# A change to a kernel

A Trainium2 kernel in Tile for eight cores. Each change is traced through the code before it is run; then its result is given, and at the end why.

## The inputs

From the reference program:

~~~python
kernel_name = 'mk_seq_postln_d1_jaxref_r2_bc0283'
_drawn_inputs = setup_float32
def setup_float32(seed: int=0):
    np.random.seed(seed)
    _w = jnp.asarray
    def _L0_attn_setup():
        import jax, jax.numpy as jnp
        import numpy as np
        import math
        HIDDEN = 512
        N_HEADS = 16
        HEAD = HIDDEN // N_HEADS
        key = jax.random.key(0)
        k1, k2, k3 = jax.random.split(key, 3)
        encodings = jax.random.normal(k1, (2, 1024, HIDDEN), dtype=jnp.float32)
        W_attn = jax.random.normal(k2, (HIDDEN, 3 * HIDDEN), dtype=jnp.float32) * 0.02
        b_attn = jnp.zeros((3 * HIDDEN,), dtype=jnp.float32)
        W_out = jax.random.normal(k3, (HIDDEN, HIDDEN), dtype=jnp.float32) * 0.02
        b_out = jnp.zeros((HIDDEN,), dtype=jnp.float32)
        return {'encodings': encodings, 'W_attn': W_attn, 'b_attn': b_attn, 'W_out': W_out, 'b_out': b_out}
    _L0_attn_in = _L0_attn_setup()
    def _L0_ffn_setup():
        import jax, jax.numpy as jnp
        import numpy as np
        CAPACITY_FACTOR = 0.5
        key = jax.random.key(0)
        ks = jax.random.split(key, 5)
        B, S, D, F = (4, 2048, 512, 2048)
        scale_in = 1.0 / np.sqrt(D)
        scale_ff = 1.0 / np.sqrt(F)
        return {'hidden_states': jax.random.normal(ks[0], (B, S, D), dtype=jnp.float32), 'w_router': jax.random.normal(ks[1], (D,), dtype=jnp.float32) * scale_in, 'W1': jax.random.normal(ks[2], (D, F), dtype=jnp.float32) * scale_in, 'b1': jnp.zeros((F,), dtype=jnp.float32), 'W2': jax.random.normal(ks[3], (F, D), dtype=jnp.float32) * scale_ff, 'b2': jnp.zeros((D,), dtype=jnp.float32)}
    _L0_ffn_in = _L0_ffn_setup()
    _d = {'L0_attn_encodings': _L0_attn_in['encodings'], 'L0_attn_W_attn': _L0_attn_in['W_attn'], 'L0_attn_b_attn': _L0_attn_in['b_attn'], 'L0_attn_W_out': _L0_attn_in['W_out'], 'L0_attn_b_out': _L0_attn_in['b_out'], 'L0_ffn_w_router': _L0_ffn_in['w_router'], 'L0_ffn_W1': _L0_ffn_in['W1'], 'L0_ffn_b1': _L0_ffn_in['b1'], 'L0_ffn_W2': _L0_ffn_in['W2'], 'L0_ffn_b2': _L0_ffn_in['b2']}
    _x0 = _d['L0_attn_encodings']
    _d['L0_attn_encodings'] = jax.random.normal(jax.random.fold_in(jax.random.key(0), 1), (8, 1024, 512), dtype=_x0.dtype)
    del _x0
    return _d
def setup_float32(seed=0):
    import zlib
    import numpy as np
    out = dict(_drawn_inputs(seed))
    spreads = {'L0_attn_b_attn': (0.0, 0.1),
     'L0_attn_b_out': (0.0, 0.1),
     'L0_ffn_b1': (0.0, 0.513),
     'L0_ffn_b2': (0.0, 0.358)}
    factors = {'L0_attn_W_attn': 2.955}
    for name, (base, spread) in spreads.items():
        noise = np.random.default_rng([zlib.crc32(name.encode()), seed]).standard_normal(out[name].shape)
        drawn = base * np.exp(spread * noise) if base else spread * noise
        out[name] = jnp.asarray(drawn.astype(out[name].dtype))
    for name, factor in factors.items():
        out[name] = (out[name] * factor).astype(out[name].dtype)
    return out
def setup_inputs():
    return {k: jnp.asarray(v).astype(jnp.bfloat16) for k, v in setup_float32(0).items()}
~~~

## The kernel

This version passes the check below. Parts that the changes do not touch are left out, as marked.

~~~python
import math
from collections import deque
from contextlib import ExitStack
from concourse import bass, mybir
from concourse.libnrt import CoreAddress, get_dma_mask_from_physical, logical_to_physical_core_id
BF = mybir.dt.bfloat16
F32 = mybir.dt.float32
F16 = mybir.dt.float16
I32 = mybir.dt.int32
U32 = mybir.dt.uint32
AF = mybir.ActivationFunctionType
ALU = mybir.AluOpType
AX = mybir.AxisListType
ENG = mybir.EngineType
P = 128
B, S, D, F = 8, 1024, 512, 2048
H, HD = 16, 32
KD = D // P
NT = S // P
CW = 256
NCH = S // CW
FT = F // P
KSEL = S // 2
NW = KSEL // P
NE = 6
SURE = KSEL - (NT - NE) * P
EPS = 1e-5
NEAR = 6
WIN = {1: [(0, 64), (64, 192), (192, 320), (320, 448)], 2: [(448, 576), (576, 704)],
       3: [(704, 832), (832, 960), (960, 1024)]}
XR = D + 4
def input_shard_spec():
    return {"L0_attn_encodings": (("core_a", "core_b", "hbm"), None, None)}
def route(arm):
    r = arm.logical % 8
    root = logical_to_physical_core_id(arm.logical - r, arm.node_id_4)
    to = CoreAddress.from_physical(root)
    return r, dict(pid=to.pnc, routing_id=to.rid,
                   dma_engine_mask=get_dma_mask_from_physical(arm.pa.phys, root))
def arrivals(arm, ranks):
    root = logical_to_physical_core_id(arm.logical, arm.node_id_4)
    return sum(get_dma_mask_from_physical(
        logical_to_physical_core_id(arm.logical + r, arm.node_id_4), root).bit_count() for r in ranks)
def kernel(tc, ins, outs):
# ... lines 45 to 53 left out
    fin = {w: nc.dram_tensor(f"fin{w}", [S, D], BF) for w in WIN}
    bas = nc.dram_tensor("bas", [S, D], BF)
    x1d = nc.dram_tensor("x1d", [S, D], BF)
    es = ExitStack()
    cst = es.enter_context(tc.sbuf_pool(name="cst", bufs=1))
    wrk = es.enter_context(tc.sbuf_pool(name="wrk", bufs=2))
    psS = es.enter_context(tc.psum_pool(name="psS", bufs=3))
    psA = es.enter_context(tc.psum_pool(name="psA", bufs=1))
    psF = es.enter_context(tc.psum_pool(name="psF", bufs=1))
    es_att = ExitStack()
    att = es_att.enter_context(tc.sbuf_pool(name="att", bufs=1))
    es_ep = ExitStack()
    ep = es_ep.enter_context(tc.sbuf_pool(name="ep", bufs=12))
    def sc(name, shape, dt):
        return cst.tile(shape, dt, name=name)
    def sa(name, shape, dt):
        return att.tile(shape, dt, name=name)
# ... lines 71 to 75 left out
    W1 = sc("W1", [P, KD, F], BF)
    W2 = sc("W2", [P, FT, D], BF)
    QK = sa("QK", [P, 2, KD, S], BF)
    V = sa("V", [P, NT, H, HD + 1], BF)
    xv = x[0].rearrange("(t p) d -> p t d", p=P)
    wav = wa[:, :].rearrange("(k p) n -> p k n", p=P)
    brow = sc("brow", [32, P], BF)
    warm = sc("warm", [P, 512], BF)
    nc.vector.memset(warm[:], 0.0)
    def load_wa(n0):
        nc.sync.dma_start(out=Wa[:, :, n0:n0 + CW], in_=wav[:, :, n0:n0 + CW])
# ... lines 87 to 103 left out
    nc.sync.dma_start(out=W1[:], in_=w1[:, :].rearrange("(k p) n -> p k n", p=P))
    nc.sync.dma_start(out=W2[:], in_=w2[:, :].rearrange("(k p) n -> p k n", p=P))
    idb = sc("idb", [P, P], BF)
    nc.vector.memset(idb[:], 1.0)
# ... lines 108 to 122 left out
    iof = wrk.tile([P, KSEL], F32, name="iof", tag="xr")
    nc.gpsimd.iota(iof[:], pattern=[[1, KSEL]], base=0, channel_multiplier=0,
                   allow_small_or_imprecise_dtypes=True)
    ioh = sc("ioh", [P, KSEL], F16)
    nc.vector.tensor_scalar(ioh[:], iof[:], -1024.0, None, ALU.add)
# ... lines 128 to 131 left out
    nc.gpsimd.iota(pidx[:, :, 0], pattern=[[1, NT]], base=0, channel_multiplier=0,
                   allow_small_or_imprecise_dtypes=True)
    nc.gpsimd.iota(pidx[:, :, 1], pattern=[[0, NT]], base=0, channel_multiplier=1,
                   allow_small_or_imprecise_dtypes=True)
    nc.vector.tensor_copy(pay[:, :, 0:2], pidx[:])
    nwsum = sc("nwsum", [P, 1], F32)
# ... lines 138 to 143 left out
    R = sc("R", [P, NT, H], F32)
    s_col = sc("s_col", [P, NT], F32)
    C = sc("C", [P, NT, CW], BF)
    cnt = sc("cnt", [P, NT], F32)
    rank = sc("rank", [P, NT], F32)
    PM = sc("PM", [P, NT, KSEL], BF)
# ... lines 150 to 154 left out
    for w in range(NW):
        info[w] = (sc(f"gate{w}", [P, 1], F32), sc(f"idx{w}", [P, 1], I32), sc(f"xs{w}", [P, D], BF),
                   sc(f"xsT{w}", [P, KD, P], BF))
    turn = [0, True]
    def bank(shape, dt, name):
        turn[0] ^= 1
        if turn[0] and turn[1]:
            return psA.tile(shape, dt, name=name, tag="a")
        return psF.tile(shape, dt, name=name, tag="f")
    def load_xT(t):
        pt = bank([P, 2, KD, P], BF, "ptx")
        for i in range(2):
            for d in range(KD):
                nc.tensor.transpose(pt[:, i, d, :], xn[:, t + i, d * P:(d + 1) * P], idb[:])
        for i in range(2):
            nc.vector.tensor_copy(xT[:, :, (t + i) * P:(t + i + 1) * P], pt[:, i, :, :])
    def qk_mm(ps, g, c0):
        for which in range(2):
            for d in range(KD):
                nc.tensor.matmul(ps[:, which * CW:(which + 1) * CW],
                                 Wa[:, d, which * D + g * P: which * D + (g + 1) * P],
                                 xT[:, d, c0:c0 + CW], start=(d == 0), stop=(d == KD - 1))
    def qk_out(ps, g, c0):
        nc.vector.tensor_tensor(QK[:, :, g, c0:c0 + CW], ps.rearrange("p (w c) -> p w c", w=2),
                                bT[:, g:g + 5:4].unsqueeze(2).to_broadcast([P, 2, CW]), ALU.add)
    def qk(g, j):
        ps = bank([P, 512], F32, "psqm")
        qk_mm(ps[:], g, j * CW)
        qk_out(ps[:], g, j * CW)
    def v_mm(ps, t):
        for d in range(KD):
            nc.tensor.matmul(ps, xT[:, d, t * P:(t + 1) * P], Wa[:, d, 2 * D:3 * D],
                             start=(d == 0), stop=(d == KD - 1))
    def vproj(t):
        ps = bank([P, 512], F32, "psv")
        v_mm(ps[:], t)
        nc.vector.tensor_copy(V[:, t, :, 0:HD], ps[:].rearrange("p (h e) -> p h e", h=H))
    scale = 1.0 / math.sqrt(HD)
    E = {}
    def score_unit(j, g, u):
        c0 = j * CW
        diag = u == j
        st = [psS.tile([P, 2, 512], F32, name=f"ps{a}", tag="s") for a in range(2)]
        for kk in range(2):
# ... lines 199 to 201 left out
            for h in range(4):
                hs = slice(HD * h, HD * (h + 1))
                nc.tensor.matmul(st[h // 2][:, h % 2, kk * CW: kk * CW + w],
                                 QK[hs, 1, g, kt * P:(kt + 1) * P], QK[hs, 0, g, c0 + q0:c0 + CW],
                                 start=True, stop=True)
        n = 384 if diag else 512
        for a in range(2):
            e = ep.tile([P, 2, 512], BF, name="e", tag="e")
            nc.scalar.activation(e[:, :, 0:n], st[a][:, :, 0:n], AF.Exp, scale=scale)
            if diag:
                m = e[:, :, :].rearrange("p h (b c) -> p h b c", c=CW)[:, :, :, 0:P]
# ... lines 213 to 215 left out
    AV = {}
    def av_group(j, g, part=None):
# ... lines 218 to 221 left out
        todo = [(u, kk, qi, h) for u in us for kk in range(2) for h in range(4) for qi in range(2)
                if not (u == j and kk == 1 and qi == 0)]
        for i, (u, kk, qi, h) in enumerate(todo):
            if part is not None and (part == 1) != (u == us[-1]):
                continue
            off = CW if (u == j and kk == 1) else kk * CW + qi * P
            nc.tensor.matmul(av[:, qi, h, :], E[j, g, u, h // 2][:, h % 2, off:off + P],
                             V[:, 2 * u + kk, 4 * g + h, :], start=(i == 0),
                             stop=(i == len(todo) - 1), skip_group_check=True)
        if part == 0:
            return
# ... lines 233 to 237 left out
    on, OT, rs, mv, sr = {}, {}, {}, {}, {}
    def o_transpose(j, g0=0, g1=KD):
        pt = bank([P, g1 - g0, 2, P], BF, "pto")
        for g in range(g0, g1):
            for qi in range(2):
                nc.tensor.transpose(pt[:, g - g0, qi, :], on[j][:, qi, g * P:(g + 1) * P], idb[:])
        nc.vector.tensor_copy(OT[j][:, g0:g1, :].rearrange("p g c -> p (g c)"),
                              pt[:].rearrange("p g q c -> p (g q c)"))
    xrs = {}
    def resid(j):
        for t in (2 * j, 2 * j + 1):
            xrs[t] = wrk.tile([P, D], F32, name="xr", tag="xr")
            nc.gpsimd.tensor_tensor(xrs[t][:], xn[:, t, :], bias[:], ALU.add)
    def out_proj(j, qi):
        if qi == 0:
            mv[j] = wrk.tile([P, 2, 2], F32, name="mv", tag="mv")
        t = 2 * j + qi
        ps = bank([P, 512], F32, "pso")
        xr = xrs[t]
        for g in range(KD):
            nc.tensor.matmul(ps[:], OT[j][:, g, qi * P:(qi + 1) * P], Wo[:, g, :],
                             start=(g == 0), stop=(g == KD - 1))
        r = wrk.tile([P, D], F32, name="r", tag="r", bufs=4)
        rs[j, qi] = r[:]
        nc.vector.tensor_tensor(r[:], ps[:], xr[:], ALU.add)
    def stats(j, qi):
        st = wrk.tile([P, 6], F32, name="st", tag="st")
        nc.vector.bn_stats(st[:], rs[j, qi])
        nc.vector.bn_aggr(mv[j][:, qi, :], st[:])
    def res_begin(ps, t):
        nc.tensor.matmul(ps, idb[:], xn[:, t, :], start=True, stop=False)
        for i in range(2):
            nc.tensor.matmul(ps, e0[:], bhl[:, i, :], start=False, stop=False)
    def res_end(j, qi, ps):
        for g in range(KD):
            nc.tensor.matmul(ps, OT[j][:, g, qi * P:(qi + 1) * P], Wo[:, g, :],
                             start=False, stop=(g == KD - 1))
        rs[j, qi] = ps
    def res_stats(j):
        mv[j] = wrk.tile([P, 2, 2], F32, name="mv", tag="mv")
        for qi in range(2):
            st = wrk.tile([P, 6], F32, name="st", tag="st")
            nc.vector.bn_stats(st[:], rs[j, qi])
            nc.vector.bn_aggr(mv[j][:, qi, :], st[:])
    def raw_mm(j, ps):
        for qi in range(2):
            t = 2 * j + qi
            for g in range(KD):
                nc.tensor.matmul(ps[:, qi, 0:3], OT[j][:, g, qi * P:(qi + 1) * P], wow3[:, g, :],
                                 start=(g == 0), stop=(g == KD - 1))
            for d in range(KD):
                nc.tensor.matmul(ps[:, qi, 3:4], xT[:, d, t * P:(t + 1) * P], bTb[:, 28 + d:29 + d],
                                 start=(d == 0), stop=(d == KD - 1))
    def raw_out(j, ps):
        sr[j] = wrk.tile([P, 2], F32, name="sr", tag="sr")
        nc.vector.reduce_sum(sr[j][:], ps[:], axis=AX.X)
    def raw_scores(j):
        ps = bank([P, 2, 4], F32, "pss")
        raw_mm(j, ps)
        raw_out(j, ps)
    last = {}
    def last_rows():
        for qi in range(2):
            res_begin(last["r"][:, qi, :], NT - 2 + qi)
        for qi in range(2):
            res_end(NCH - 1, qi, last["r"][:, qi, :])
        raw_mm(NCH - 1, last["s"])
    def keep(t0, t1, src):
        for t in range(t0, t1):
            for w in WIN:
                a, b = max(t * P, WIN[w][0][0]) - t * P, min(t * P + P, WIN[w][-1][1]) - t * P
                if a < b:
                    nc.sync.dma_start(out=fin[w][t * P + a:t * P + b, :], in_=src[a:b, t - t0, :])
        for to in (bas[:, :], out[0]):
            own.append(nc.sync.dma_start(out=to[t0 * P:t1 * P, :].rearrange("(t p) d -> p t d", p=P),
                                         in_=src[:, 0:t1 - t0, :]))
    own = []
    x1r = x1d[:, :].rearrange("(t p) d -> p t d", p=P)
    rstd_, nb_ = {}, {}
    def norm_a(j):
        mean, var = mv[j][:, :, 0], mv[j][:, :, 1]
        t1 = wrk.tile([P, 2], F32, name="t1", tag="t1")
        rstd_[j] = wrk.tile([P, 2], F32, name="rstd", tag="rstd")
        nb_[j] = wrk.tile([P, 2], F32, name="nb", tag="nb")
        nc.vector.tensor_scalar(t1[:], var, EPS, None, ALU.add)
        nc.gpsimd.tensor_tensor(rstd_[j][:], t1[:], mhalf[:], ALU.pow)
        nc.vector.scalar_tensor_tensor(nb_[j][:], mean, nwsum[:], sr[j][:], ALU.mult, ALU.add)
    def norm_s(j):
        nc.vector.scalar_tensor_tensor(s_col[:, 2 * j:2 * j + 2], nb_[j][:], cb[:], rstd_[j][:], ALU.add, ALU.mult)
    def norm_b(j, act):
        mean, var, rstd = mv[j][:, :, 0], mv[j][:, :, 1], rstd_[j]
        a = wrk.tile([P, 2], F32, name="a", tag="a")
        t2 = wrk.tile([P, 2], F32, name="t2", tag="t2")
        nm = wrk.tile([P, 2], F32, name="nm", tag="nm")
        nb1 = wrk.tile([P, 2], F32, name="nb1", tag="nb1")
        nb2 = wrk.tile([P, 2], F32, name="nb2", tag="nb2")
        base = wrk.tile([P, 2, D], BF, name="base", tag="base")
# ... lines 335 to 360 left out
    def compare(j):
        pr = bank([P, 2, P], F32, "psr")
        for qi in range(2):
            nc.tensor.transpose(pr[:, qi, :], s_col[:, 2 * j + qi:2 * j + qi + 1].to_broadcast([P, P]), idf[:])
        if j < NCH - 1:
            s2 = wrk.tile([P, 2, P], F32, name="s2", tag="s2")
            nc.vector.tensor_copy(s2[:], pr[:])
            pr = s2
        ahead[j] = pr
# ... lines 370 to 374 left out
        def both(u):
            nc.vector.tensor_scalar(C[:, u, :], prf, s_col[:, u:u + 1], None, ALU.is_le, ALU.add,
                                    accum_out=cnt[:, u:u + 1])
        def first():
            nc.vector.tensor_scalar(C[:, a, P:], pr[:, 1, :], s_col[:, a:a + 1], None, ALU.is_le, ALU.add,
                                    accum_out=cnt[:, a:a + 1])
        def own_tile(i, u):
            dd = C[:, u, i * P:(i + 1) * P]
            nc.vector.scalar_tensor_tensor(dd, pr[:, i, :], s_col[:, u:u + 1], tri[:], ALU.is_le, ALU.mult)
            nc.vector.scalar_tensor_tensor(dd, pr[:, i, :], s_col[:, u:u + 1], dd, ALU.is_lt, ALU.max)
# ... lines 385 to 387 left out
    def ranks(j):
        a, b = 2 * j, 2 * j + 1
        rp = bank([P, 2], F32, "rp")
        for i in range(2):
            us = [a + k for k in range(i + 1)] + list(range(a))
            for n, u in enumerate(us):
                nc.tensor.matmul(rp[:, i:i + 1], C[:, u, i * P:(i + 1) * P], ones[:, 0:1],
                                 start=(n == 0), stop=(n == len(us) - 1))
        if a:
            nc.vector.scalar_tensor_tensor(rank[:, 0:a], rank[:, 0:a], float(2 * P), cnt[:, 0:a],
# ... lines 398 to 400 left out
    def setup_a():
        pb = bank([P, 512], F32, "psb")
        for g in range(KD):
            nc.tensor.matmul(pb[:], bTb[:, 8 + g:9 + g].to_broadcast([P, P]), Wo[:, g, :],
                             start=(g == 0), stop=(g == KD - 1))
        nc.vector.tensor_tensor(bias[:], pb[:], bob[:], ALU.add)
    def setup_b():
        nc.vector.tensor_copy(bhl[:, 0, :], bias[:])
        nc.vector.tensor_tensor(bhl[:, 1, :], bias[:], bhl[:, 0, :], ALU.subtract)
    junk = sc("junk", [P, D], BF)
    def setup_c():
        nc.vector.reduce_sum(nwsum[:], wrb[:], axis=AX.X)
        nc.vector.tensor_scalar(nwsum[:], nwsum[:], -1.0, None, ALU.mult)
        nc.vector.scalar_tensor_tensor(junk[:], bias[:], 1.0, wrb[:], ALU.mult, ALU.mult, accum_out=cb[:])
    def setup_w(g):
        nc.vector.scalar_tensor_tensor(junk[:], Wo[:, g, :], 1.0, wrb[:], ALU.mult, ALU.mult,
                                       accum_out=wow[:, g:g + 1])
    def setup_z():
        for i in range(3):
            nc.vector.tensor_copy(wow3[:, :, i], wow[:])
            if i < 2:
                nc.vector.tensor_tensor(wow[:], wow[:], wow3[:, :, i], ALU.subtract)
    def gates(t0, t1):
        nc.scalar.activation(gt[:, t0:t1], s_col[:, t0:t1], AF.Tanh, scale=0.5)
    def pays(t0, t1):
        g = gt[:, t0:t1]
        nc.vector.tensor_scalar(g, g, 0.25, 0.25, ALU.mult, ALU.add)
        nc.vector.tensor_copy(pay[:, t0:t1, 2], g)
        nc.vector.tensor_tensor(pay[:, t0:t1, 3], g, pay[:, t0:t1, 2], ALU.subtract)
    def places(sel, n):
        pp_ = bank([P, NT], F32, "pp_")
        nc.tensor.matmul(pp_[:, 0:n], tri[:], sel[:, 0:n], start=True, stop=False)
        for t in range(n - 1):
            nc.tensor.matmul(pp_[:, t + 1:n], ones[:], sel[:, t:t + 1].to_broadcast([P, n - 1 - t]),
                             start=False, stop=(t == n - 2))
        nc.vector.scalar_tensor_tensor(place[:, 0:n], sel[:, 0:n], -1024.0, pp_[:, 0:n], ALU.mult, ALU.add)
    def certain():
        nc.vector.tensor_scalar(selr[:, 0:NE], rank[:, 0:NE], float(SURE), None, ALU.is_lt)
        places(selr, NE)
        nc.vector.tensor_scalar(selc[:, 0:NE], place[:, 0:NE], P - 1024.0, None, ALU.is_lt)
    def others():
        nc.vector.scalar_tensor_tensor(selr[:], rank[:], float(KSEL), selc[:], ALU.is_lt, ALU.subtract)
        places(selr, NT)
    def onehot(w, t0, t1):
        a = max(w - 1, 0) * P
        nc.vector.tensor_tensor(PM[:, t0:t1, w * P:(w + 1) * P],
                                ioh[:, a:a + P].unsqueeze(1).to_broadcast([P, t1 - t0, P]),
                                place[:, t0:t1].unsqueeze(2).to_broadcast([P, t1 - t0, P]), ALU.is_equal)
    def fetch(w):
        n = NT if w else NE
        gate, idx, xs, xsT = info[w]
        pp = bank([P, 4], F32, "pp")
        for t in range(n):
            nc.tensor.matmul(pp[:], PM[:, t, w * P:(w + 1) * P], pay[:, t, :], start=(t == 0), stop=(t == n - 1))
        pl = wrk.tile([P, 4], F32, name="pl", tag="pl")
        nc.vector.tensor_copy(pl[:], pp[:])
        nc.vector.scalar_tensor_tensor(pl[:, 0:1], pl[:, 0:1], float(P), pl[:, 1:2], ALU.mult, ALU.add)
        nc.vector.tensor_scalar(idx[:], pl[:, 0:1], float(S - 1), None, ALU.min)
        if w == NW - 1:
            nc.vector.tensor_scalar(last_at[:], pl[:, 0:1], -1024.0 - WIN[w][0][0], None, ALU.add)
        nc.gpsimd.indirect_dma_start(
            out=xs[:], out_offset=None, in_=x1d[:, :],
            in_offset=bass.IndirectOffsetOnAxis(ap=idx[:].bitcast(U32), axis=0))
        nc.vector.tensor_tensor(gate[:], pl[:, 2:3], pl[:, 3:4], ALU.add)
    def gather_T(w, pts):
        n = NT if w else NE
        for d in range(KD):
            pt = pts[d * len(pts) // KD]
            for t in range(n):
                nc.tensor.matmul(pt[:, d % (KD // len(pts)), :], x1b[:, t, d * P:(d + 1) * P],
                                 PM[:, t, w * P:(w + 1) * P], start=(t == 0), stop=(t == n - 1))
        m = KD // len(pts)
        for k, pt in enumerate(pts):
            nc.vector.tensor_copy(info[w][3][:, k * m:(k + 1) * m, :], pt)
    def gather_half(k):
        pt = bank([P, 2, P], F32, "ptg")
        for d in range(2):
            for t in range(NE):
                nc.tensor.matmul(pt[:, d, :], x1b[:, t, (2 * k + d) * P:(2 * k + d + 1) * P], PM[:, t, 0:P],
                                 start=(t == 0), stop=(t == NE - 1))
        nc.vector.tensor_copy(info[0][3][:, 2 * k:2 * k + 2, :], pt[:])
    def rows_T(w):
        gate, idx, xs, xsT = info[w]
        pt = bank([P, KD, P], BF, "ptg")
        for d in range(KD):
            nc.tensor.transpose(pt[:, d, :], xs[:, d * P:(d + 1) * P], idb[:])
        nc.vector.tensor_copy(xsT[:], pt[:])
# ... lines 488 to 491 left out
    qoff = sc("qoff", [P, NT], F32)
    nc.gpsimd.iota(qoff[:], pattern=[[P, NT]], base=0, channel_multiplier=0, allow_small_or_imprecise_dtypes=True)
    def guard_a():
        cl = wrk.tile([P, NT * H], F32, name="cl", tag="cl", bufs=1)
        rf = R[:].rearrange("p t h -> p (t h)")
        nc.vector.tensor_scalar(cl[:], rf, 1e-25, 1e25, ALU.max, ALU.min)
        nc.vector.scalar_tensor_tensor(cl[:], rf, 1.0, cl[:], ALU.mult, ALU.is_equal, accum_out=okn[:])
    def guard_b():
        pf = bank([1, 1], F32, "pf")
        nc.tensor.matmul(pf[:], okn[:], ones[:, 0:1], start=True, stop=True)
        nc.vector.tensor_copy(flag[:], pf[:])
    def guard():
        v = nc.values_load(flag[:], min_val=0, max_val=P * NT * H)
        with tc.If(v < P * NT * H, preferred_fallthrough_block=False):
            with tc.sbuf_pool(name="fb", bufs=1) as fb:
                exact(fb)
    def early():
        return [lambda: (gates(0, NE), certain()), lambda: onehot(0, 0, NE),
                lambda: (pays(0, NE), gather_T(0, [bank([P, KD, P], F32, "ptg")[:]])), lambda: fetch(0)]
    def exact(fb):
        onf = fb.tile([P, NT, D], BF, name="onf")
        base = fb.tile([P, NT, D], BF, name="basef")
        kpos = fb.tile([P, S], F32, name="kpos")
        nc.gpsimd.iota(kpos[:], pattern=[[1, S]], base=0, channel_multiplier=-1,
                       allow_small_or_imprecise_dtypes=True)
        mk = fb.tile([P, S], F32, name="mkf")
        qm = fb.tile([P, 4, P], BF, name="qm")
        nc.vector.memset(qm[:], 0.0)
        sm = fb.tile([P, S], F32, name="sm")
        ng = fb.tile([P, S], F32, name="ng")
        em = fb.tile([P, S], BF, name="em")
        eT = fb.tile([P, NT, P], BF, name="eT")
        oT = fb.tile([P, KD, P], BF, name="oTf")
        c1 = fb.tile([P, 8], F32, name="c1")
        st = fb.tile([P, 6], F32, name="stf")
        with tc.For_i(0, NT, 1) as t:
            td = bass.ds(t, 1)
            with tc.For_i(0, KD, 1) as g:
                for h in range(4):
                    hs = slice(HD * h, HD * (h + 1))
                    nc.vector.tensor_copy(qm[hs, h, :], QK[hs, 0, bass.ds(g, 1), bass.ds(t * P, P)])
                with tc.For_i(0, 4, 1) as h:
                    ps = psS.tile([P, 2, 512], F32, name="psx", tag="s")
                    for k in range(2):
                        nc.tensor.matmul(ps[:, k, :], qm[:, bass.ds(h, 1), :],
                                         QK[:, 1, bass.ds(g, 1), k * 512:(k + 1) * 512], start=True, stop=True)
                    nc.vector.tensor_scalar(mk[:], kpos[:], qoff[:, td], None, ALU.is_le)
                    nc.vector.tensor_tensor(sm[:], ps[:].rearrange("p a c -> p (a c)"), mk[:], ALU.mult)
# ... lines 540 to 544 left out
                    pt = psF.tile([P, NT, P], BF, name="ptx2", tag="f")
# ... lines 546 to 548 left out
                    av = psF.tile([P, HD + 1], F32, name="avx", tag="f")
# ... lines 550 to 553 left out
                    nc.vector.tensor_scalar(onf[:, td, bass.ds(g * P + h * HD, HD)], av[:, 0:HD],
                                            c1[:, 1:2], None, ALU.mult)
            pt = psF.tile([P, KD, P], BF, name="ptx3", tag="f")
            for g in range(KD):
                nc.tensor.transpose(pt[:, g, :], onf[:, td, g * P:(g + 1) * P], idb[:])
            nc.vector.tensor_copy(oT[:], pt[:])
            ps = psF.tile([P, D], F32, name="psx3", tag="f")
            for g in range(KD):
                nc.tensor.matmul(ps[:], oT[:, g, :], Wo[:, g, :], start=(g == 0), stop=(g == KD - 1))
            r = sm[:, 0:D]
            nc.vector.tensor_tensor(r, ps[:], bias[:], ALU.add)
            nc.vector.tensor_tensor(r, r, xn[:, td, :], ALU.add)
            nc.vector.bn_stats(st[:], r)
            nc.vector.bn_aggr(c1[:, 2:4], st[:])
            nc.vector.tensor_scalar(c1[:, 4:5], c1[:, 3:4], EPS, None, ALU.add)
            nc.gpsimd.tensor_tensor(c1[:, 4:5], c1[:, 4:5], mhalf[:, 0:1], ALU.pow)
            nc.vector.tensor_scalar(r, r, c1[:, 2:3], c1[:, 4:5], ALU.subtract, ALU.mult)
            nc.vector.scalar_tensor_tensor(ng[:, 0:D], r, 1.0, wrb[:], ALU.mult, ALU.mult, accum_out=s_col[:, td])
            nc.vector.tensor_copy(x1b[:, td, :], r)
            nc.vector.tensor_tensor(c1[:, 5:6], c1[:, 4:5], c1[:, 4:5], ALU.mult)
            nc.vector.tensor_scalar(c1[:, 5:6], c1[:, 5:6], c1[:, 3:4], EPS / 4, ALU.mult, ALU.add)
            nc.gpsimd.tensor_tensor(c1[:, 5:6], c1[:, 5:6], mhalf[:, 0:1], ALU.pow)
            nc.vector.tensor_scalar(base[:, td, :], r, c1[:, 5:6], None, ALU.mult)
        nc.sync.dma_start(out=x1r[:, 0:NE, :], in_=x1b[:, 0:NE, :])
        keep(0, NE, base)
        ps = psS.tile([P, NT, P], F32, name="psx4", tag="s")
        for t in range(NE):
            nc.tensor.transpose(ps[:, t, :], s_col[:, t:t + 1].to_broadcast([P, P]), idf[:])
        n = NE * P
        sr_, lt, eq = sm[:, 0:n], mk[:, 0:n], ng[:, 0:n]
        nc.vector.tensor_copy(sr_, ps[:].rearrange("p t c -> p (t c)")[:, 0:n])
        with tc.For_i(0, NE, 1) as u:
            ud = bass.ds(u, 1)
            nc.vector.tensor_scalar(lt, kpos[:, 0:n], qoff[:, ud], None, ALU.is_lt)
            nc.vector.scalar_tensor_tensor(eq, sr_, s_col[:, ud], lt, ALU.is_equal, ALU.mult, accum_out=c1[:, 6:7])
            nc.vector.tensor_scalar(eq, sr_, s_col[:, ud], None, ALU.is_gt, ALU.add, accum_out=c1[:, 7:8])
            nc.vector.tensor_tensor(rank[:, ud], c1[:, 6:7], c1[:, 7:8], ALU.add)
        for step in early():
            step()
        nc.vector.tensor_copy(on[NCH - 1][:], onf[:, NT - 2:NT, :])
        o_transpose(NCH - 1)
        last_rows()
    units = [(j, g, u) for j in range(NCH) for g in range(KD) for u in [j] + list(range(j))]
    with es, tc.manual_schedule(engines={ENG.PE, ENG.DVE, ENG.Activation}):
        wp = psF.tile([P, 512], F32, name="wp", tag="f")
        for _ in range(8):
            nc.tensor.matmul(wp[:], warm[:, 0:P], warm[:], start=True, stop=True)
        load_xT(0)
        ps0 = bank([P, 512], F32, "psqm")
        qk_mm(ps0[:], 0, 0)
        pt = psS.tile([P, 32], BF, name="ptb", tag="s")
        nc.tensor.transpose(pt[:], brow[:], idb[0:32, 0:32])
        nc.vector.tensor_copy(bT[:], pt[:])
        nc.vector.tensor_copy(bTb[:], pt[:])
        qk_out(ps0[:], 0, 0)
        for j in range(NCH):
            on[j] = att.tile([P, 2, D], BF, name="on", tag="on", bufs=NCH)
            OT[j] = att.tile([P, KD, CW], BF, name="OT", tag="OT", bufs=NCH)
        L = NCH - 1
        F1 = {
            3: [lambda: qk(1, 1)], 4: [lambda: vproj(2)], 5: [lambda: qk(2, 1)], 6: [lambda: vproj(3)],
            7: [lambda: qk(3, 1)], 8: [lambda: load_xT(4)], 9: [lambda: qk(0, 2)], 10: [lambda: qk(1, 2)],
            11: [lambda: vproj(4)], 12: [lambda: vproj(5)], 13: [setup_a], 14: [lambda: qk(2, 2)], 15: [lambda: out_proj(0, 0)],
            16: [lambda: qk(3, 2)], 17: [lambda: raw_scores(0), lambda: out_proj(0, 1)], 18: [lambda: load_xT(6)],
            19: [lambda: out_proj(1, 0), lambda: vproj(6)], 20: [lambda: qk(0, 3)], 21: [lambda: compare(0)], 22: [lambda: out_proj(1, 1)],
            23: [lambda: raw_scores(1), lambda: vproj(7)], 24: [lambda: ranks(0)], 25: [lambda: qk(1, 3)],
            26: [lambda: compare(1), lambda: out_proj(2, 0)], 27: [lambda: out_proj(2, 1)],
            28: [lambda: raw_scores(2)], 29: [lambda: qk(2, 3)], 30: [lambda: ranks(1), lambda: compare(2)], 31: [lambda: qk(3, 3)],
            34: [lambda: onehot(0, 0, NE)], 35: [lambda: gather_half(0)],
            36: [lambda: o_transpose(L, 1, 2)], 37: [lambda: gather_half(1)],
            38: [lambda: fetch(0), lambda: o_transpose(L, 2, 3)],
        }
        F2 = {
            3: [lambda: av_group(0, 0), lambda: setup_w(0)], 4: [lambda: av_group(0, 1), lambda: setup_w(1)],
            5: [lambda: av_group(0, 2), lambda: setup_w(2)], 6: [lambda: av_group(0, 3), lambda: setup_w(3)],
            7: [lambda: av_group(1, 0)], 8: [setup_z], 11: [lambda: o_transpose(0)], 13: [lambda: resid(0)],
            14: [lambda: o_transpose(1)], 15: [lambda: stats(0, 0)], 16: [setup_c], 17: [lambda: stats(0, 1), lambda: norm_a(0)],
            18: [lambda: resid(1), lambda: norm_s(0), lambda: norm_b(0, False)], 19: [setup_b], 20: [lambda: stats(1, 0)], 21: [lambda: compare_b(0, 0, 2)],
            22: [lambda: compare_b(0, 2), lambda: stats(1, 1)], 23: [lambda: norm_a(1)],
            24: [lambda: resid(2), lambda: norm_s(1), lambda: norm_b(1, False)], 25: [lambda: o_transpose(2)], 26: [lambda: compare_b(1, 0, 2)],
            27: [lambda: stats(2, 0), lambda: compare_b(1, 2)], 28: [lambda: stats(2, 1), lambda: norm_a(2)],
            29: [lambda: norm_s(2), lambda: norm_b(2, False)], 30: [lambda: compare_b(2, 0, 4)], 31: [lambda: compare_b(2, 4)],
            32: [lambda: o_transpose(L, 0, 1)], 33: [lambda: ranks(2), lambda: gates(0, NE), certain], 34: [lambda: pays(0, NE)],
        }
        qk(1, 0)
        score_unit(*units[0])
        qk(2, 0)
        score_unit(*units[1])
        qk(3, 0)
        load_xT(2)
        score_unit(*units[2])
        qk(0, 1)
        score_unit(*units[3])
        vproj(0)
        vproj(1)
        for n in range(3, len(units)):
            j, g, u = units[n]
            if n + 1 < len(units):
                score_unit(*units[n + 1])
            if n + 1 == len(units):
                last["r"] = psS.tile([P, 2, 512], F32, name="pso3", tag="s")
                av_group(j, g, 0)
                res_begin(last["r"][:, 0, :], NT - 2)
            for step in F1.get(n, []):
                step()
            if n > 7 and u == j:
                av_group(*units[n - 1][:2])
            for step in F2.get(n, []):
                step()
        av_group(L, KD - 1, 1)
        res_begin(last["r"][:, 1, :], NT - 1)
        turn[1] = False
        last["s"] = psA.tile([P, 2, 4], F32, name="pss3", tag="a")
        o_transpose(L, 3, 4)
        guard_a()
        res_end(L, 0, last["r"][:, 0, :])
        guard_b()
        res_end(L, 1, last["r"][:, 1, :])
        raw_mm(L, last["s"])
        es_ep.close()
        guard()
        nc.scalar.activation(warm[0:1, 0:1], mhalf[0:1, 0:1], AF.Gelu_apprx_tanh)
        res_stats(L)
        raw_out(L, last["s"])
        norm_a(L)
        norm_s(L)
        es_att.close()
        ffn = es.enter_context(tc.sbuf_pool(name="ffn", bufs=2))
        hT = {}
        def up(w, q):
            if q == 0:
                hT[w] = ffn.tile([P, FT, P], BF, name="hT", tag="hT")
            xsT, hp = info[w][3], psS.tile([P, 2, 512], F32, name="hp", tag="s")[:, 0, :]
            for ff in range(4):
                f = q * 4 + ff
                for d in range(KD):
                    nc.tensor.matmul(hp[:, ff * P:(ff + 1) * P], W1[:, d, f * P:(f + 1) * P], xsT[:, d, :],
                                     start=(d == 0), stop=(d == KD - 1))
            for ff in range(4):
                f = q * 4 + ff
                nc.scalar.activation(hT[w][:, f, :], hp[:, ff * P:(ff + 1) * P], AF.Gelu_apprx_tanh,
                                     bias=bT[:, 12 + f:13 + f])
        yps, yx = {}, {}
        def down(w, q0, q1):
            if q0 == 0:
                yps[w] = psA.tile([P, 512], F32, name="yp", tag="a")
            for f in range(q0 * 4, q1 * 4):
                nc.tensor.matmul(yps[w][:], hT[w][:, f, :], W2[:, f, :], start=(f == 0), stop=(f == FT - 1))
        lnv = {}
        def finish(w):
            finish_a(w)
            finish_b(w)
        def finish_a(w):
            gate, idx, xs, xsT = info[w]
            xb = ffn.tile([P, D], F32, name="xb", tag="xb")
            nc.vector.scalar_tensor_tensor(xb[:], b2b[:], gate[:], xs[:], ALU.mult, ALU.add)
            u_ = ffn.tile([P, D], F32, name="u_", tag="u_")
            nc.vector.scalar_tensor_tensor(u_[:], yps[w][:], gate[:], xb[:], ALU.mult, ALU.add)
            st = ffn.tile([P, 6], F32, name="st2", tag="st")
            mv2 = ffn.tile([P, 2], F32, name="mv2", tag="mv2")
            nc.vector.bn_stats(st[:], u_[:])
            nc.vector.bn_aggr(mv2[:], st[:])
            t1 = ffn.tile([P, 1], F32, name="t12", tag="t12")
            nc.vector.tensor_scalar(t1[:], mv2[:, 1:2], EPS / 4, None, ALU.add)
            nc.gpsimd.tensor_tensor(t1[:], t1[:], mhalf[:, 0:1], ALU.pow)
            lnv[w] = u_, mv2, t1
        def finish_b(w):
            gate, idx, xs, xsT = info[w]
            u_, mv2, t1 = lnv[w]
            yb = ffn.tile([P, XR], BF, name="yb", tag="yb")
            yx[w] = yb
            nc.vector.tensor_copy(yb[:, D:D + 2].bitcast(I32), idx[:])
            nc.vector.tensor_scalar(yb[:, D + 2:D + 4], idx[:].to_broadcast([P, 2]),
                                    float(WIN[max(w, 1)][0][0]), None, ALU.is_lt)
            nc.vector.tensor_scalar(yb[:, 0:D], u_[:], mv2[:, 0:1], t1[:], ALU.subtract, ALU.mult)
            if w == NW - 1:
                merge_b(yb)
            for arm in tc.SwitchCoreId([ENG.Pool, ENG.SP], n=128):
                r, to = route(arm)
                if r in near:
                    cc.remote_dma(landN[w][:, r - 1], yb[:], remote_sem=sem["n", w, r if w == NW - 1 else 0], **to)
                elif r in far:
                    if w > 1:
                        cc.remote_dma(landT[w][:, r - NEAR], yb[:], remote_sem=sem[w, "t"], **to)
                    for k, (a, b) in enumerate(WIN[w] if w == NW - 1 else []):
                        cc.remote_dma(land[w][k][:, r - NEAR], merged[0:b - a, k, :], remote_sem=sem[w, k], **to)
                    for v in range(max(w, 1), NW if w < NW - 1 else 0):
                        nc.gpsimd.indirect_dma_start(
                            out=fin[v][:, :], out_offset=bass.IndirectOffsetOnAxis(ap=idx[:].bitcast(U32), axis=0),
                            in_=yb[:, 0:D], in_offset=None)
                        if v > w or w == 0:
                            continue
                        for k, (a, b) in enumerate(WIN[w]):
                            cc.remote_dma(land[w][k][:, r - NEAR], fin[w][a:b, :], remote_sem=sem[w, k], **to)
                    if w == NW - 2:
                        for k, (a, b) in enumerate(WIN[NW - 1]):
                            nc.sync.dma_start(out=stay[0:b - a, k, :], in_=fin[NW - 1][a:b, :])
                else:
                    for v, ks in puts_of[w]:
                        if ks == [0]:
                            put(arm, 0, yb)
                        else:
                            near_put(arm, v, ks)
                    if w > 1:
                        cc.wait_inc(sem[w, "t"], arrivals(arm, far), acquire=[landT[w][:]])
                    if w:
                        for k, (a, b) in enumerate(WIN[w]):
                            cc.wait_inc(sem[w, k], arrivals(arm, far), acquire=[land[w][k][:]])
                            store(arm, far, out[NEAR:, a:b, :].rearrange("b p d -> p b d"), land[w][k][:])
        def near_put(arm, w, ks):
            for k in ks:
                if w == NW - 1:
                    cc.wait_inc(sem["n", w, k], arrivals(arm, [k]), acquire=[landN[w][:, k - 1]])
                elif k == near[0]:
                    cc.wait_inc(sem["n", w, 0], arrivals(arm, near), acquire=[landN[w][:]])
                put(arm, k, landN[w][:, k - 1])
        NL = len(WIN[NW - 1])
        WL = [b - a for a, b in WIN[NW - 1]]
        LO = [sum(WL[:k]) for k in range(NL + 1)]
        hit = ffn.tile([P, LO[NL] + P], BF, name="hit", bufs=1)
        free = ffn.tile([P, NL], F32, name="free", bufs=1)
        diag = ffn.tile([P, NL, P], BF, name="diag", bufs=1)
        stay = ffn.tile([P, NL, D], BF, name="stay", bufs=1)
        merged = ffn.tile([P, NL, D], BF, name="merged", bufs=1)
        pm = []
        def merge_hits():
            nc.vector.tensor_scalar(hit[:, 0:LO[NL]], ioh[:, 0:LO[NL]], last_at[:], None, ALU.is_equal)
        def merge_free():
            pc = psF.tile([P, NL], F32, name="pc", tag="f")
            for k in range(NL):
                nc.tensor.matmul(pc[:, k:k + 1], hit[:, LO[k]:LO[k] + P], ones[:, 0:1], start=True, stop=True)
            nc.vector.tensor_scalar(free[:], pc[:], -1.0, 1.0, ALU.mult, ALU.add)
            for k in range(NL):
                nc.vector.tensor_scalar(diag[:, k, :], idb[:], free[:, k:k + 1], None, ALU.mult)
        def merge_a():
            wp = psF.tile([P, 512], F32, name="wp", tag="f")
            for _ in range(6):
                nc.tensor.matmul(wp[:], warm[:, 0:P], warm[:], start=True, stop=True)
            for k, n in enumerate(WL):
                pm.append(psS.tile([P, 2, 512], F32, name="pm", tag="s")[:, 0, :])
                nc.tensor.matmul(pm[k][0:n, :], diag[0:n, k, 0:n], stay[0:n, k, :], start=True, stop=False)
        def merge_b(yb):
            for k, n in enumerate(WL):
                nc.tensor.matmul(pm[k][0:n, :], hit[:, LO[k]:LO[k + 1]], yb[:, 0:D], start=False, stop=True)
                half = D // 2 if k == NL - 1 else D * ((k + 1) % 2)
                if half:
                    nc.vector.tensor_copy(merged[0:n, k, 0:half], pm[k][0:n, 0:half])
                if half < D:
                    nc.scalar.activation(merged[0:n, k, half:D], pm[k][0:n, half:D], AF.Copy)
        puts, stores = {}, {}
        near, far = range(1, NEAR), range(NEAR, B)
        rows = deque((w, k) for w in range(NW) for k in near)
        puts_of = {}
        for w, early, after in ((0, 0, 0), (1, 5, 2), (2, 3, 4), (3, 1, len(near))):
            puts_of[w] = ([(v, [k]) for v, k in [rows.popleft() for _ in range(early)]] + [(w, [0])]
                          + [(v, [k]) for v, k in [rows.popleft() for _ in range(after)]])
        def store(arm, ranks, to, row):
            i = nc.sync.dma_start(out=to, in_=row)
            for o in puts.get(arm.logical, []):
                tc.declare_no_dep(i.ins, o.ins, reason="rows of other ranks")
            stores.setdefault(arm.logical, []).append((ranks, i))
        def put(arm, r, row):
            i = nc.gpsimd.indirect_dma_start(
                out=out[:, :, :].rearrange("b s d -> (b s) d"), element_offset=r * S * D,
                out_offset=bass.IndirectOffsetOnAxis(ap=row[:, D:D + 2].bitcast(U32), axis=0),
                in_=row[:, 0:D], in_offset=None)
            mine = puts.setdefault(arm.logical, [])
            for o in mine + (own if r else []) + [st for ranks, st in stores[arm.logical] if r not in ranks]:
                tc.declare_no_dep(i.ins, o.ins, reason="other rows")
            mine.append(i)
        def ship(ks):
            for arm in tc.SwitchCoreId([ENG.Pool, ENG.SP], n=128):
                r, to = route(arm)
                if r == 0 and ks[0] == 0:
                    cc.wait_entry_barrier(synchronizes=[landB[0][:]])
                for k in ks:
                    if r in near:
                        cc.remote_dma(landB[k][:, r - 1], bas[k * CW:(k + 1) * CW, :].rearrange("(t p) d -> p t d", p=P),
                                      remote_sem=sem["b", k], **to)
        def take(ks):
            for arm in tc.SwitchCoreId([ENG.Pool, ENG.SP], n=128):
                r, to = route(arm)
                for k in ks:
                    if r == 0:
                        cc.wait_inc(sem["b", k], arrivals(arm, near), acquire=[landB[k][:]])
                        for i in near:
                            store(arm, [i], out[i, k * CW:(k + 1) * CW, :].rearrange("(t p) d -> p t d", p=P),
                                  landB[k][:, i - 1])
        def late_rows():
            mk = ffn.tile([P, NW, B - NEAR], F32, name="mk", bufs=1)
            m1 = ffn.tile([P, 1], BF, name="m1", bufs=1)
            nc.vector.memset(mk[:], 0.0)
            for i in landT:
                nc.vector.tensor_copy(mk[:, i, :], landT[i][:, :, D + 2])
            with nc.allow_low_precision("a count of at most 24"):
                nc.vector.reduce_sum(m1[:], mk[:].rearrange("p i b -> p (i b)"), axis=AX.X)
            pf = psF.tile([1, 1], F32, name="pl8", tag="f")
            nc.tensor.matmul(pf[:], m1[:], ones[:, 0:1], start=True, stop=True)
            nc.vector.tensor_copy(late[:], pf[:])
            v = nc.values_load(late[:], min_val=0, max_val=P * (B - NEAR) * NW)
            with tc.If(v > 0, preferred_fallthrough_block=False):
                for i in landT:
                    for r in far:
                        row = landT[i][:, r - NEAR, :]
                        ix = ffn.tile([P, 1], I32, name="ix", tag="ix")
                        nc.vector.tensor_scalar(ix[:], row[:, D:D + 2].bitcast(I32), r * S, None, ALU.add)
                        nc.gpsimd.indirect_dma_start(
                            out=out[:, :, :].rearrange("b s d -> (b s) d"),
                            out_offset=bass.IndirectOffsetOnAxis(ap=ix[:].bitcast(U32), axis=0),
                            in_=row[:, 0:D], in_offset=None)
        land = {w: [ffn.tile([b - a, B - NEAR, D], BF, name=f"land{w}{k}", bufs=1)
                    for k, (a, b) in enumerate(WIN[w])] for w in WIN}
        landT = {w: ffn.tile([P, B - NEAR, XR], BF, name=f"landT{w}", bufs=1) for w in range(2, NW)}
        landN = {w: ffn.tile([P, NEAR - 1, XR], BF, name=f"landN{w}", bufs=1) for w in range(NW)}
        landB = [ffn.tile([P, NEAR - 1, 2, D], BF, name=f"landB{k}", bufs=1) for k in range(NCH)]
        late = ffn.tile([1, 1], I32, name="late", bufs=1)
        for i in landT:
            nc.vector.memset(landT[i][:, :, D:XR], 0.0)
        nc.vector.memset(stay[:], 0.0)
        nc.vector.memset(hit[:], 0.0)
        shared = [t[:] for w in land for t in land[w]] + [t[:] for t in [*landT.values(), *landN.values(), *landB]]
        keys = ([(w, k) for w in WIN for k in range(len(WIN[w]))] + [(w, "t") for w in landT] + [("b", k) for k in range(NCH)]
                + [("n", w, 0) for w in range(NW - 1)] + [("n", NW - 1, r) for r in near])
        with tc.collective(replica_groups=groups, shared_outs=shared, sems=len(keys)) as cc:
            sem = dict(zip(keys, cc.sems))
            up(0, 0)
            up(0, 1)
            compare(L)
            compare_b(L)
            up(0, 2)
            norm_b(L, True)
            up(0, 3)
            gates(NE, NT)
            down(0, 0, 2)
            ranks(L)
            down(0, 2, 3)
            others()
            down(0, 3, 4)
            ship([0, 3])
            take([0, 3, 1, 2])
            onehot(1, 0, 4)
            onehot(1, 4, NT)
            onehot(2, 0, NT)
            gather_T(1, [psF.tile([P, 2, P], F32, name="ptg", tag="f")[:],
                         psS.tile([P, 2, 512], F32, name="ptg1", tag="s")[:, 0, 0:2 * P].rearrange("p (d c) -> p d c", c=P)])
            pays(NE, NT)
            up(1, 0)
            fetch(1)
            fetch(2)
            ship([1, 2])
            up(1, 1)
            up(1, 2)
            finish_a(0)
            onehot(3, 0, NT)
            up(1, 3)
            finish_b(0)
            down(1, 0, 2)
            fetch(3)
            down(1, 2, 3)
            rows_T(2)
            down(1, 3, 4)
            up(2, 0)
            finish(1)
            for q in range(1, 4):
                up(2, q)
            rows_T(3)
            merge_hits()
            down(2, 0, 4)
            up(3, 0)
            finish(2)
            up(3, 1)
            merge_free()
            up(3, 2)
            up(3, 3)
            down(3, 0, 4)
            finish_a(3)
            merge_a()
            finish_b(3)
        late_rows()
~~~

## The check

Each version is built for the chip and then run in the instruction-level simulator with its race detector on. The run must end, and the outputs must be finite and agree with the reference within bounds. A version can fail by a data race, a semaphore race, a deadlock, NaN or inf, wrong values, a read of memory that it has not written, or a refusal by the build. The simulator fills memory that was never written with NaN and refuses most reads of bytes that still belong to an earlier tile. Tile gives a tile its slot at its first write; tiles of one tag take their slots in the order in which the code first writes them, while other ready work may be reordered; a deadlock over slots is found when the kernel is built.

## Change 1, to the kernel above

~~~diff
--- before.py
+++ after.py
@@ -696,9 +696,15 @@
         yps, yx = {}, {}
         def down(w, q0, q1):
             if q0 == 0:
-                yps[w] = psA.tile([P, 512], F32, name="yp", tag="a")
+                yps[w] = [psA.tile([P, 512], F32, name="yp", tag="a")]
             for f in range(q0 * 4, q1 * 4):
-                nc.tensor.matmul(yps[w][:], hT[w][:, f, :], W2[:, f, :], start=(f == 0), stop=(f == FT - 1))
+                nc.tensor.matmul(yps[w][0][:], hT[w][:, f, :], W2[:, f, :], start=(f == 0), stop=(f == FT - 1))
+        def down_halves(w):
+            yps[w] = [psA.tile([P, D // 2], F32, name="yp", tag="a"), psF.tile([P, D // 2], F32, name="yph", tag="f")]
+            for k, yp in enumerate(yps[w]):
+                for f in range(FT):
+                    nc.tensor.matmul(yp[:], hT[w][:, f, :], W2[:, f, k * D // 2:(k + 1) * D // 2],
+                                     start=(f == 0), stop=(f == FT - 1))
         lnv = {}
         def finish(w):
             finish_a(w)
@@ -708,10 +714,13 @@
             xb = ffn.tile([P, D], F32, name="xb", tag="xb")
             nc.vector.scalar_tensor_tensor(xb[:], b2b[:], gate[:], xs[:], ALU.mult, ALU.add)
             u_ = ffn.tile([P, D], F32, name="u_", tag="u_")
-            nc.vector.scalar_tensor_tensor(u_[:], yps[w][:], gate[:], xb[:], ALU.mult, ALU.add)
-            st = ffn.tile([P, 6], F32, name="st2", tag="st")
+            n = len(yps[w])
+            st = ffn.tile([P, n, 6], F32, name="st2", tag=f"st{n}")
             mv2 = ffn.tile([P, 2], F32, name="mv2", tag="mv2")
-            nc.vector.bn_stats(st[:], u_[:])
+            for k, yp in enumerate(yps[w]):
+                c = slice(k * D // n, (k + 1) * D // n)
+                nc.vector.scalar_tensor_tensor(u_[:, c], yp[:], gate[:], xb[:, c], ALU.mult, ALU.add)
+                nc.vector.bn_stats(st[:, k, :], u_[:, c])
             nc.vector.bn_aggr(mv2[:], st[:])
             t1 = ffn.tile([P, 1], F32, name="t12", tag="t12")
             nc.vector.tensor_scalar(t1[:], mv2[:, 1:2], EPS / 4, None, ALU.add)
@@ -733,8 +742,6 @@
                 if r in near:
                     cc.remote_dma(landN[w][:, r - 1], yb[:], remote_sem=sem["n", w, r if w == NW - 1 else 0], **to)
                 elif r in far:
-                    if w > 1:
-                        cc.remote_dma(landT[w][:, r - NEAR], yb[:], remote_sem=sem[w, "t"], **to)
                     for k, (a, b) in enumerate(WIN[w] if w == NW - 1 else []):
                         cc.remote_dma(land[w][k][:, r - NEAR], merged[0:b - a, k, :], remote_sem=sem[w, k], **to)
                     for v in range(max(w, 1), NW if w < NW - 1 else 0):
@@ -745,6 +752,8 @@
                             continue
                         for k, (a, b) in enumerate(WIN[w]):
                             cc.remote_dma(land[w][k][:, r - NEAR], fin[w][a:b, :], remote_sem=sem[w, k], **to)
+                    if w > 1:
+                        cc.remote_dma(landT[w][:, r - NEAR], yb[:], remote_sem=sem[w, "t"], **to)
                     if w == NW - 2:
                         for k, (a, b) in enumerate(WIN[NW - 1]):
                             nc.sync.dma_start(out=stay[0:b - a, k, :], in_=fin[NW - 1][a:b, :])
@@ -786,9 +795,9 @@
             for k in range(NL):
                 nc.vector.tensor_scalar(diag[:, k, :], idb[:], free[:, k:k + 1], None, ALU.mult)
         def merge_a():
-            wp = psF.tile([P, 512], F32, name="wp", tag="f")
+            wp = psS.tile([P, 2, 512], F32, name="wp", tag="s")
             for _ in range(6):
-                nc.tensor.matmul(wp[:], warm[:, 0:P], warm[:], start=True, stop=True)
+                nc.tensor.matmul(wp[:, 1, :], warm[:, 0:P], warm[:], start=True, stop=True)
             for k, n in enumerate(WL):
                 pm.append(psS.tile([P, 2, 512], F32, name="pm", tag="s")[:, 0, :])
                 nc.tensor.matmul(pm[k][0:n, :], diag[0:n, k, 0:n], stay[0:n, k, :], start=True, stop=False)
@@ -869,8 +878,9 @@
         late = ffn.tile([1, 1], I32, name="late", bufs=1)
         for i in landT:
             nc.vector.memset(landT[i][:, :, D:XR], 0.0)
-        nc.vector.memset(stay[:], 0.0)
-        nc.vector.memset(hit[:], 0.0)
+        def blank():
+            nc.vector.memset(stay[:], 0.0)
+            nc.vector.memset(hit[:], 0.0)
         shared = [t[:] for w in land for t in land[w]] + [t[:] for t in [*landT.values(), *landN.values(), *landB]]
         keys = ([(w, k) for w in WIN for k in range(len(WIN[w]))] + [(w, "t") for w in landT] + [("b", k) for k in range(NCH)]
                 + [("n", w, 0) for w in range(NW - 1)] + [("n", NW - 1, r) for r in near])
@@ -907,6 +917,7 @@
             onehot(3, 0, NT)
             up(1, 3)
             finish_b(0)
+            blank()
             down(1, 0, 2)
             fetch(3)
             down(1, 2, 3)
@@ -925,7 +936,7 @@
             merge_free()
             up(3, 2)
             up(3, 3)
-            down(3, 0, 4)
+            down_halves(3)
             finish_a(3)
             merge_a()
             finish_b(3)
~~~

### Trace

1. The hunks, in the diff's order.
 - `down`: `yps[w]` becomes a one-element list; tile `yp` still on psA tag "a".
 - New `down_halves(w)`: `yp` [128, 256] F32 on psA "a" and `yph` [128, 256] F32 on psF "f", with 16 matmuls into each half.
 - `finish_a`: a loop over the parts, `st` becomes [P, n, 6] with tag "st1" or "st2", one `bn_stats` per part, one `bn_aggr`.
 - `finish_b`: the far ranks' send into `landT[w]` (semaphore `sem[w, "t"]`) moves behind the `fin` scatters and `land` sends.
 - `merge_a`: `wp` moves from psF "f" to psS "s", using `wp[:, 1, :]`.
 - The memsets of `stay` and `hit` move into `blank()`, called after `finish_b(0)`.
 - `down(3, 0, 4)` becomes `down_halves(3)`.

2. List form. Readers of `yps` are `down` and `finish_a` only. For w = 0, 1, 2, `down` stores the list when `q0 == 0`: `down(0, 0, 2)`, `down(1, 0, 2)`, `down(2, 0, 4)`. Later calls index `yps[w][0]`. For w = 3 `down_halves` stores two tiles before `finish_a(3)` reads them. Every name is bound before use.

3. Matmuls of `down_halves(3)`. k = 0: f = 0 has start, columns `0 * 512 // 2` = 0 to 256; f = 7 adds; f = 15 stops. k = 1: columns 256 to 512, the same sequence into `yph`. The stationary operand `hT[3][:, f, :]` for f = 0..15 is written by the activations of `up(3, 0)` to `up(3, 3)`, all earlier in the code. Can the second half's start flag spoil the first half's sum? The Trainium skill's page on PSUM says that `first_mm` clears the bits of the whole 2 KiB bank. The tiles sit in different pools and each PSUM tile is padded to a bank, so they are two banks, and half 0 is already complete anyway. Output width 256 is within one bank.

4. PSUM totals. psS has 3 slots of 4 KiB, six banks; psA and psF have one each; eight in all. The new tiles use 1 KiB in the existing one-bank slots, so no pool grows.

5. Slot of tag "a". Before `yps[3]` comes `yps[2]`, whose last reader is the `scalar_tensor_tensor` in `finish(2)`. `finish(2)` stands before `up(3, 1)`, so the DVE instruction precedes and does not depend on `down_halves(3)`. The wait closes forward.

6. Slot of tag "f". The order near the end is `pc` in `merge_free`, then `yph`, then `pl8` in `late_rows`. `pc` is read by `nc.vector.tensor_scalar(free[:], pc[:], ...)` before `down_halves`. Would the old `wp` have blocked here? With `wp` on "f", it would have waited for `yph` until the DVE read it; the move removes that wait. `pl8` waits for `finish_a(3)`'s last `scalar_tensor_tensor`, which precedes it in the code. No cycle.

7. Slots of tag "s" in `merge_a`. First writes: hp(3,0), hp(3,1), hp(3,2), hp(3,3), `wp`, pm0, pm1, pm2. That is four tiles in `merge_a` over three slots; is the fourth stuck? pm0, pm1 and pm2 are all held until `merge_b`, three slots exactly. `wp` has only PE accessors, the six matmuls, and they come before pm2's matmul in PE order, so its release depends on nothing later. hp slots are freed by Gelu activations that precede. With `wp` in one slot, pm0 and pm1 take the other two and pm2 takes `wp`'s slot after the sixth warm matmul. Nothing in `merge_a` requires `wp` after that. No fourth holder remains.

8. Does `wp` disturb pm2's accumulation? `wp[:, 1, :]` is the second bank of the slot (512 F32 = 2 KiB), while pm uses `[:, 0, :]`. Whichever pm inherits the slot opens with `start=True` in `merge_a` and adds with `start=False` in `merge_b`. No other matmul enters those banks between, since nothing on tag "s" is created after pm2. `wp` is never read.

9. `finish_a(3)`, n = 2. k = 0: c = 0..256, reads psA, `gate[:]`, `xb[:, 0:256]`; writes `u_[:, 0:256]`; `bn_stats` writes `st[:, 0, :]`. k = 1: c = 256..512 from psF, `st[:, 1, :]`. Both parts are [128, 256] and `st` rows are 6 wide. Each DVE instruction has one PSUM tensor input, which the Trainium skill's PSUM page permits. The DVE may read half 0 while PE still writes half 1: different banks, so no collision.

10. Is `bn_aggr(mv2[:], st[:])` over [128, 2, 6] right? All 12 values per partition are written before it, two equal chunks of 256, and its task is to aggregate chunk statistics. Mean and variance over 512 follow, so `EPS / 4` still applies to the same variance. For n = 1, `st` is [128, 1, 6] with c = 0..512, the old computation. The Trainium skill does not say how `bn_aggr` takes a three-dimensional input; equal chunk counts leave no weighting doubt. Tags "st1" and "st2" have separate slots of 24 and 48 bytes, so the growth is under a few hundred bytes per partition even with padding.

11. The moved `landT` send. For w = 2 on a far rank: scatter into `fin[2]`, three... in fact `WIN[2]` has two windows, so two `land` sends, then the scatter into `fin[3]` and `continue`, then `landT[2]`, then the `stay` loads. For w = 3 the v-range is empty; three `merged` sends come first, then `landT[3]`. The guard `w > 1` matches the receiver's `if w > 1`.

12. The receiver waits `cc.wait_inc(sem[w, "t"], arrivals(arm, far), acquire=[landT[w][:]])` before the `land` waits, opposite to the new send order. Can that hang? Senders do not wait for anything the receiver does after that wait: as data the `land` sends need only the sender's own `fin` or `merged`. So all sends are issued regardless. Each semaphore has its own key, so another window's arrivals cannot satisfy this wait; counts per key are unchanged at one send per far rank.

13. Does the later send expose `yb` or `landT`? `yb` for w = 2 uses one of two slots; no later than w = 3 exists, so no rewrite follows. `landT[w][:, :, D:XR]` is memset on the receiver before the collective, and the sends moved only later. `late_rows` reads `landT` after the acquiring waits.

14. `blank()`. Who reads `stay` and `hit` before it? `hit`: written by `merge_hits`, read by `merge_free` and `merge_b`. `stay`: loaded by DMA in `finish_b(2)`, read by `merge_a`. All stand after `blank()`, which is between `finish_b(0)` and `down(1, 0, 2)`. `finish_b(0)` touches neither, because the `stay` load is under `w == NW - 2` and `merge_b` under `w == NW - 1`. So the zeros precede the DMA and `is_equal` writes, and ranks without the load still read zeros. The pad `hit[:, LO[NL]:]` (320 to 448) is zeroed too and read for k = 2 in `merge_free`, columns 256 to 384.

15. Did anything rely on the early memsets? `stay` and `hit` are not in `shared`, so no remote core writes them. Their bytes may overlay the closed `att` pool; a later first write only lengthens the gap to its readers. Between neighbours on DVE (`finish_b(0)`'s copies and later `fetch(3)`), the memsets read no operand, and the users of `att` all stand before them in the code, so a wait cycle is unlikely.

16. Weighing. The riskiest new accesses are the four tag-"s" tiles over three slots and the halved `bn_aggr`. The first closes on `nc.tensor.matmul(wp[:, 1, :], ...)` being the only use of `wp`; the second on both rows of `st` being written. No fault survives on the printed lines, so the forecast is that the check passes.

Verdict before the run: it passes the check (chance of passing: 88 in 100).

### Result

The version passed the check.

## Why change 1 passed

A near version failed with a data race:

~~~text
concourse.bass_interp.WorkerRaceCondition: Worker process crashed during simulation: 1 (exit code 1)
Worker 1 raised bass_rust.RaceCondition: Multi-core race on landT2_2452: prior op issued by core 0, current op issued by core 7 (detected on core 0)
WRITE(landT2_2452) without proper synchronization with prior op WRITE(landT2_2452) which is core 0 DVE instruction #234, but this WRITE is only synchronized with core 0 DVE instructions through #184.
Prior Instruction I-3953 : DVE Memset wait:S[DMAHOSTGEN0_88]>=16 out=[dt.uint32@landT2_2452_set+256:[[516, 128], [258, 2], [1, 2]]] mode=Const constant=0  layer=timed_kernel
[cut]
~~~

From that version to this one:

~~~diff
--- before.py
+++ after.py
@@ -877,7 +877,7 @@
         landB = [ffn.tile([P, NEAR - 1, 2, D], BF, name=f"landB{k}", bufs=1) for k in range(NCH)]
         late = ffn.tile([1, 1], I32, name="late", bufs=1)
+        for i in landT:
+            nc.vector.memset(landT[i][:, :, D:XR], 0.0)
         def blank():
-            for i in landT:
-                nc.vector.memset(landT[i][:, :, D:XR], 0.0)
             nc.vector.memset(stay[:], 0.0)
             nc.vector.memset(hit[:], 0.0)
~~~

The easiest place to break was `blank()`, which moves memsets from before `with tc.collective(...)` to a point inside it, behind `finish_b(0)`. Inside the collective, a peer's remote write can land at any time. It is ordered only with what this core did before their last synchronisation.

The line that keeps the version right is `nc.vector.memset(landT[i][:, :, D:XR], 0.0)`, which still stands before the collective. `stay` and `hit` are not in `shared`. Only this core's own instructions touch them, and Tile orders those.

The near version had the `landT` memset in `blank()`. Its run names a WRITE of `landT2_2452` on core 0 by DVE Memset #234. The conflicting WRITE was issued by core 7 and is synchronised with core 0's DVE only through #184. The memset's offset 256 in uint32 is bf16 column 512, which is `D`, and its two words are `D:XR`. The other write is likely `cc.remote_dma(landT[w][:, r - NEAR], yb[:], ...)` with w = 2 and r = 7. That #184 marks the entry into the collective is likely, not printed.

The rule comes from the message: a write that is meant to come before a peer's write to the same buffer must lie within the point to which that peer is synchronised. The receiver's `cc.wait_inc(sem[w, "t"], ...)` orders its later accesses to `landT`, not its earlier ones, so it cannot order an earlier memset.

On a chip. No chip run of this version is shown, and a pass in the simulator leaves that open.

The trace in hindsight. The forecast was right. Steps 13 and 15 decided it: step 13 notes that `landT` "is memset on the receiver before the collective", and step 15 that `stay` and `hit` "are not in `shared`". Step 16 ranked the tag-"s" slots and `bn_aggr` as riskiest, above this ordering.

Step 2 is false in one detail: `down_halves` also reads `yps`, in `enumerate(yps[w])`, right after it stores the list, so the step's conclusion holds. Recounted: `hit` has 320 + 128 = 448 columns, `merge_a` makes four tiles over three slots, and `st` takes 24 or 48 bytes.

The pass settles the doubt about `bn_aggr` on [128, 2, 6] in the simulator only; the doubt about a deadlock over the slots is settled when the kernel is built. Step 12's hang question also closes because `cc.wait_inc` executes nothing by default.

To carry over. When initialising memsets are moved into a collective, check for each buffer whether peers write it. Those in `shared_outs` must stay before the point that the peers synchronise with, while purely local ones need only precede their local users.
